# A change to a kernel

A Trainium2 kernel in Tile for eight cores. Each change is traced through the code before it is run; then its result is given, and at the end why.

## The inputs

From the reference program:

~~~python
kernel_name = 'mk_flamingo_gated_d1_seqx_r4_5b48bb'
~~~

The reference program's inputs, by name, type and shape, before any split over the cores:

~~~text
x: bfloat16 [4, 512, 512]
fside_BxS2xS2_0: bfloat16 [4, 512, 512]
ctx_1024: bfloat16 [4, 512, 256]
g_xattn: bfloat16 [1]
g_ffn: bfloat16 [1]
L0_ffn_gate_weight: bfloat16 [32, 512]
L0_ffn_gate_up_proj: bfloat16 [32, 384, 512]
L0_ffn_down_proj: bfloat16 [32, 512, 192]
~~~

## The kernel

This version passes the check below.

~~~python
from concourse import bass, mybir
from concourse.masks import make_identity
F32 = mybir.dt.float32
BF = mybir.dt.bfloat16
F16 = mybir.dt.float16
F32R = mybir.dt.float32r
ALU = mybir.AluOpType
AF = mybir.ActivationFunctionType
AX = mybir.AxisListType
EPS_Q = 1e-6
EPS_LN = 1e-5
QMAX = 127.0
MAGIC = 1536.0
CAP = 48
J = CAP // 16
NE = 32
EL = 4
def input_shard_spec():
    ab = ("core_a", "core_b")
    return {
        "x": (ab, "hbm", None),
        "fside_BxS2xS2_0": (ab, None, None),
        "ctx_1024": (ab, None, None),
        "L0_ffn_gate_up_proj": (("core_a", "core_b", "hbm"), None, None),
        "L0_ffn_down_proj": (("core_a", "core_b", "hbm"), None, None),
    }
def kernel(tc, ins, outs):
    nc = tc.nc
    with (
        nc.allow_low_precision(reason="bf16 matmul operands"),
        tc.sbuf_pool(name="sb", bufs=1) as sb,
        tc.sbuf_pool(name="sw", bufs=2) as sw,
        tc.psum_pool(name="pp", bufs=6) as pp,
        tc.psum_pool(name="pa", bufs=1) as pa,
    ):
        ET = mybir.EngineType
        with tc.manual_schedule(engines={ET.PE, ET.Activation, ET.DVE, ET.Pool}):
            emit(tc, nc, ins, outs, sb, sw, pp, pa)
def emit(tc, nc, ins, outs, sb, sw, pp, pa):
    V, S, G, T = nc.vector, nc.scalar, nc.gpsimd, nc.tensor
    def ps(shape, dt):
        return pp.tile(shape, dt, tag="mm", name="mm")
    fill_no = [0]
    def pf(shape, dt):
        fill_no[0] += 1
        return pa.tile(shape, dt, tag=f"acc{fill_no[0] % 2}", name="fill")
    ax_own = sb.tile([128, 4], F32, name="ax_own")
    ax_all = sb.tile([128, 8, 4], F32, name="ax_all")
    aa_own = sb.tile([128, 2], F32, name="aa_own")
    aa_all = sb.tile([128, 8, 2], F32, name="aa_all")
    snd = sb.tile([128, 2, 8, 8 * CAP], BF, name="snd")
    rcv = sb.tile([128, 2, 8, 8 * CAP], BF, name="rcv")
    ysnd = snd[:].rearrange("p h o f -> p (h o f)").rearrange("p (e j f) -> p e j f", e=EL, j=J)
    yrcv = sb.tile([128, EL, J, 512], BF, name="yrcv")
    x3 = sb.tile([128, 2, 512], BF, name="x3")
    xall = sb.tile([128, 2, 8, 512], BF, name="xall")
    x_sb = sb.tile([128, 2, 512], BF, name="x_sb")
    w_sb = sb.tile([128, 4, 512], BF, name="w_sb")
    dw_sb = sb.tile([128, 4, 256], BF, name="dw_sb")
    gw_sb = sb.tile([32, 512], BF, name="gw_sb")
    gx = sb.tile([128, 2], BF, name="gx")
    gup = sb.tile([128, EL, 3, 512], BF, name="gup")
    dwn = sb.tile([128, EL, 4, 192], BF, name="dwn")
    xd = ins["x"].rearrange("b t d -> (b t) d").rearrange("(t p) d -> t p d", p=128)
    wd_ = ins["fside_BxS2xS2_0"].rearrange("b t d -> (b t) d").rearrange("(r p) d -> p r d", p=128)
    cd = ins["ctx_1024"].rearrange("b t d -> (b t) d").rearrange("(r p) d -> p r d", p=128)
    nc.sync.dma_start(out=x_sb[:, 0], in_=xd[0])
    nc.scalar.dma_start(out=x_sb[:, 1], in_=xd[1])
    nc.sync.dma_start(out=w_sb[:], in_=wd_)
    nc.sync.dma_start(out=dw_sb[:], in_=cd)
    nc.sync.dma_start(out=gw_sb[:], in_=ins["L0_ffn_gate_weight"][:, :])
    gud = ins["L0_ffn_gate_up_proj"]
    for e in range(EL):
        nc.sync.dma_start(out=gup[:, e, 0], in_=gud[e, 0:128, :])
        nc.sync.dma_start(out=gup[:, e, 1], in_=gud[e, 192:320, :])
        nc.sync.dma_start(out=gup[0:64, e, 2], in_=gud[e, 128:192, :])
        nc.sync.dma_start(out=gup[64:128, e, 2], in_=gud[e, 320:384, :])
        nc.sync.dma_start(out=dwn[:, e], in_=ins["L0_ffn_down_proj"][e].rearrange("(m p) d -> p m d", p=128))
    nc.sync.dma_start(out=gx[:, 0:1], in_=ins["g_xattn"][None, :].to_broadcast([128, 1]))
    nc.sync.dma_start(out=gx[:, 1:2], in_=ins["g_ffn"][None, :].to_broadcast([128, 1]))
    idf = sb.tile([128, 128], F32, name="idf")
    idb = sb.tile([128, 128], BF, name="idb")
    idh = sb.tile([128, 128], F16, name="idh")
    dum = sb.tile([128, 4], F32, name="dum")
    mhalf = sb.tile([128, 4], F32, name="mhalf")
    half = sb.tile([128, 4], F32, name="half")
    V.memset(dum[:], 0.0)
    S.activation(dum[:, 1:2], dum[:, 0:1], AF.Silu)
    make_identity(nc, idf[:])
    V.memset(mhalf[:], -0.5)
    V.memset(half[:], 0.5)
    V.tensor_copy(idb[:], idf[:])
    V.tensor_copy(idh[:], idf[:])
    pid = nc.vector.partition_id()
    pb = nc.vector.snap((pid // 2) * 2)
    tri = sb.tile([128, 128], BF, name="tri")
    G.memset(tri[:], 0.0)
    G.affine_select(out=tri[:], in_=tri[:], compare_op=ALU.is_ge, fill=1.0, base=0, pattern=[[-1, 128]], channel_multiplier=1)
    onesb = sb.tile([128, 128], BF, name="onesb")
    G.memset(onesb[:], 1.0)
    onesf = sb.tile([128, 128], F32, name="onesf")
    G.memset(onesf[:], -1.0 / 512.0)
    iota = sb.tile([128, CAP, 8], BF, name="iota")
    G.iota(iota[:], pattern=[[1, CAP], [0, 8]], base=1, channel_multiplier=0, allow_small_or_imprecise_dtypes=True)
    lgb = sb.tile([128, 2, 41], F32, name="lgb")
    G.memset(lgb[:], -1e30)
    rst = sb.tile([128, 2, 41], F32, name="rst")
    G.memset(rst[:], 1.0)
    G.memset(rst[:, :, 32:33], 0.0)
    wgT = sb.tile([128, EL, 4, 384], BF, name="wgT")
    wdT = sb.tile([128, EL, 2, 512], BF, name="wdT")
    def unit_g(e, m):
        pt = pf([128, 4, 128], BF)
        for c in range(4):
            T.transpose(pt[:, c, :], gup[:, e, m, c * 128:(c + 1) * 128], idb[:])
        S.copy(wgT[:, e, :, m * 128:(m + 1) * 128], pt[:])
    def unit_d(e, hh):
        n = 128 if hh == 0 else 64
        pt = pf([n, 4, 128], BF)
        for m in range(4):
            T.transpose(pt[:, m, :], dwn[:, e, m, hh * 128:hh * 128 + n], idb[:])
        S.copy(wdT[0:n, e, hh, :], pt[:].rearrange("p a b -> p (a b)"))
    units = [(unit_g, e, m) for e in range(EL) for m in range(3)] + [(unit_d, e, hh) for e in range(EL) for hh in range(2)]
    def fill(n):
        for _ in range(n):
            if units:
                f, e, m = units.pop(0)
                f(e, m)
    def ln_tiles(nm):
        st = sb.tile([128, 2, 6], F32, name=nm + "st")
        mv = sb.tile([128, 2, 2], F32, name=nm + "mv")
        ve = sb.tile([128, 2], F32, name=nm + "ve")
        rstd = sb.tile([128, 2], F32, name=nm + "rstd")
        return st, mv, ve, rstd
    st1, mv, ve1, rstd = ln_tiles("l1")
    for t in range(2):
        V.bn_stats(st1[:, t, :], x_sb[:, t, :])
        V.bn_aggr(mv[:, t, :], st1[:, t, :])
    V.tensor_scalar(ve1[:], mv[:, :, 1], EPS_LN, None, ALU.add)
    G.tensor_tensor(rstd[:], ve1[:], mhalf[:, 0:2], ALU.pow)
    absw = sb.tile([128, 4, 512], BF, name="absw")
    absd = sb.tile([128, 4, 256], BF, name="absd")
    for r in range(2):
        S.activation(absw[:, 2 * r:2 * r + 2], w_sb[:, 2 * r:2 * r + 2], AF.Abs)
    S.activation(absd[:], dw_sb[:], AF.Abs)
    xnb = sb.tile([128, 2, 512], BF, name="xnb")
    for t in range(2):
        V.tensor_scalar(xnb[:, t, :], x_sb[:, t, :], mv[:, t, 0:1], rstd[:, t:t + 1], ALU.subtract, ALU.mult)
    pT = ps([128, 4, 256], BF)
    for t in range(2):
        for c in range(4):
            T.transpose(pT[:, c, t * 128:(t + 1) * 128], xnb[:, t, c * 128:(c + 1) * 128], idb[:])
    V.tensor_reduce(ax_own[:], pT[:], AX.X, ALU.max, apply_absolute_value=True)
    G8 = [list(range(8))]
    with tc.collective(
        replica_groups=G8,
        shared_outs=[ax_all[:], aa_all[:], rcv[:], yrcv[:], xall[:]],
        sems=10,
    ) as cc:
        sem = cc.sems
        def gather(own, alls, sm):
            inc = cc.remote_dma_broadcast_einops(alls[:], own[:], remote_sem=sm, repeat="R p f -> S p R f")
            cc.wait_inc(sm, inc, acquire=[alls[:]])
        def smooth(alls, rw, n, nm, mid):
            z = sb.tile([128, n], F32, name=nm + "z")
            s = sb.tile([128, n], F32, name=nm + "s")
            rs = sb.tile([128, n], F32, name=nm + "rs")
            V.scalar_tensor_tensor(z[:].unsqueeze(1), alls[:, bass.ds(pb, 1), :], EPS_Q, alls[:, bass.ds(pb + 1, 1), :], ALU.max, ALU.max)
            V.tensor_tensor(z[:], z[:], rw[:], ALU.mult)
            G.tensor_tensor(s[:], z[:], half[:, 0:n], ALU.pow)
            mid()
            V.tensor_scalar(s[:], s[:], EPS_Q, None, ALU.max)
            V.reciprocal(rs[:], s[:])
            return s, rs
        def bcast(dst, s, n):
            for c in range(n):
                T.matmul(dst[:, c * 128:(c + 1) * 128], s[:, c:c + 1].to_broadcast([128, 128]).bitcast(F32R), idf[:].bitcast(F32R),
                         start=True, stop=True)
        def colmax(absv, n, nm):
            c1 = sb.tile([128, 2, n * 128], BF, name=nm + "c1")
            c2 = sb.tile([128, n * 128], BF, name=nm + "c2")
            am = sb.tile([128, n], F32, name=nm + "am")
            rw = sb.tile([128, n], F32, name=nm + "rw")
            V.tensor_tensor(c1[:], absv[:, 0:2], absv[:, 2:4], ALU.max)
            V.tensor_tensor(c2[:], c1[:, 0], c1[:, 1], ALU.max)
            pW = ps([128, n, 128], BF)
            for c in range(n):
                T.transpose(pW[:, c, :], c2[:, c * 128:(c + 1) * 128], idb[:])
            V.tensor_reduce(am[:], pW[:], AX.X, ALU.max)
            V.tensor_scalar(am[:], am[:], EPS_Q, None, ALU.max)
            V.reciprocal(rw[:], am[:])
            return rw
        gather(ax_own, ax_all, sem[0])
        raw = colmax(absw[:], 4, "w")
        gwT = sb.tile([128, 4, 32], F32, name="gwT")
        pg = pf([128, 4, 32], BF)
        for c in range(4):
            T.transpose(pg[:, c, :], gw_sb[:, c * 128:(c + 1) * 128], idb[0:32, 0:32])
        S.copy(gwT[:], pg[:])
        pgs = pf([128, 32], F32)
        for c in range(4):
            T.matmul(pgs[:], onesf[:], gwT[:, c, :], start=c == 0, stop=c == 3)
        gws = sb.tile([128, 32], F32, name="gws")
        S.copy(gws[:], pgs[:])
        fill(3)
        rad = [None]
        def mid1():
            rad[0] = colmax(absd[:], 2, "d")
        s1, rs1 = smooth(ax_all, raw, 4, "s1", mid1)
        pS = ps([128, 512], F32)
        pR = ps([128, 512], F32)
        bcast(pS, s1, 4)
        bcast(pR, rs1, 4)
        Ssb = sb.tile([128, 512], F32, name="Ssb")
        S.copy(Ssb[:], pS[:])
        def row_scale(am, n, nm):
            sc = sb.tile([128, n], F32, name=nm + "sc")
            iv = sb.tile([128, n], F32, name=nm + "iv")
            V.tensor_scalar(sc[:], am, EPS_Q, 1.0 / QMAX, ALU.max, ALU.mult)
            V.reciprocal(iv[:], sc[:])
            return sc, iv
        xdT = sb.tile([128, 4, 256], BF, name="xdT")
        xs = sb.tile([128, 2, 512], F32, name="xs")
        xam = sb.tile([128, 2], F32, name="xam")
        xq = sb.tile([128, 2, 512], F16, name="xq")
        xdq = sb.tile([128, 2, 512], BF, name="xdq")
        ws = sb.tile([128, 4, 512], F32, name="ws")
        wam = sb.tile([128, 4], F32, name="wam")
        wsc = sb.tile([128, 4], F32, name="wsc")
        wiv = sb.tile([128, 4], F32, name="wiv")
        wqT = sb.tile([128, 4, 512], BF, name="wqT")
        def wmax(r):
            V.tensor_reduce(wam[:, r:r + 1], ws[:, r, :], AX.X, ALU.max, apply_absolute_value=True)
        def wrow(r):
            V.tensor_scalar(wsc[:, r:r + 1], wam[:, r:r + 1], EPS_Q, 1.0 / QMAX, ALU.max, ALU.mult)
            V.reciprocal(wiv[:, r:r + 1], wsc[:, r:r + 1])
        def wquant(r):
            q = sw.tile([128, 512], F16, name="wq")
            S.activation(q[:], ws[:, r, :], AF.Identity, bias=MAGIC, scale=wiv[:, r:r + 1])
            pt = ps([128, 4, 128], F16)
            for c in range(4):
                T.transpose(pt[:, c, :], q[:, c * 128:(c + 1) * 128], idh[:])
            return pt
        def wev(r, pt, eng):
            if eng == 0:
                V.tensor_scalar(wqT[:, :, r * 128:(r + 1) * 128], pt[:], -MAGIC, None, ALU.add)
            else:
                S.activation(wqT[:, :, r * 128:(r + 1) * 128], pt[:], AF.Identity, bias=-MAGIC)
        G.tensor_tensor(ws[:, 0, :], w_sb[:, 0, :], Ssb[:], ALU.mult)
        G.tensor_tensor(ws[:, 1, :], w_sb[:, 1, :], Ssb[:], ALU.mult)
        V.tensor_tensor(ws[:, 2, :], w_sb[:, 2, :], pS[:], ALU.mult)
        wmax(2)
        fill(2)
        for t in range(2):
            V.scalar_tensor_tensor(xs[:, t, :], x_sb[:, t, :], mv[:, t, 0:1], pR[:], ALU.subtract, ALU.mult)
            if t == 0:
                wrow(2)
                p2 = wquant(2)
            V.tensor_reduce(xam[:, t:t + 1], xs[:, t, :], AX.X, ALU.max, apply_absolute_value=True)
        wev(2, p2, 1)
        fill(1)
        wmax(0)
        V.tensor_tensor(xam[:], xam[:], rstd[:], ALU.mult)
        wrow(0)
        xsc, xiv = row_scale(xam[:], 2, "x")
        V.tensor_tensor(xiv[:], xiv[:], rstd[:], ALU.mult)
        p0 = wquant(0)
        V.tensor_tensor(ws[:, 3, :], w_sb[:, 3, :], pS[:], ALU.mult)
        for t in range(2):
            S.activation(xq[:, t, :], xs[:, t, :], AF.Identity, bias=MAGIC, scale=xiv[:, t:t + 1])
        wmax(3)
        px = []
        for t in range(2):
            V.tensor_scalar(xdq[:, t, :], xq[:, t, :], -MAGIC, xsc[:, t:t + 1], ALU.add, ALU.mult)
            pt = ps([128, 4, 128], BF)
            for c in range(4):
                T.transpose(pt[:, c, :], xdq[:, t, c * 128:(c + 1) * 128], idb[:])
            px.append(pt)
        wrow(3)
        wmax(1)
        wrow(1)
        p3 = wquant(3)
        wev(0, p0, 0)
        S.copy(xdT[:, :, 0:128], px[0][:])
        S.copy(xdT[:, :, 128:256], px[1][:])
        p1 = wquant(1)
        wev(3, p3, 1)
        wev(1, p1, 0)
        aT = sb.tile([128, 2, 256], F32, name="aT")
        for i in range(2):
            pG = ps([128, 256], F32)
            pU = ps([128, 256], F32)
            for (pp_, r) in (((pU, 2), (pG, 0)) if i == 0 else ((pU, 3), (pG, 1))):
                for k in range(4):
                    T.matmul(pp_[:], wqT[:, k, r * 128:(r + 1) * 128], xdT[:, k, :], start=k == 0, stop=k == 3)
            sg = sw.tile([128, 256], F32, name="sg")
            S.activation(sg[:], pG[:], AF.Silu, scale=wsc[:, i:i + 1])
            V.scalar_tensor_tensor(aT[:, i, :], pU[:], wsc[:, 2 + i:3 + i], sg[:], ALU.mult, ALU.mult)
            V.tensor_reduce(aa_own[:, i:i + 1], aT[:, i, :], AX.X, ALU.max, apply_absolute_value=True)
        gather(aa_own, aa_all, sem[1])
        G.tensor_tensor(gwT[:], gwT[:], gws[:].unsqueeze(1).to_broadcast([128, 4, 32]), ALU.add)
        tg = sb.tile([128, 2], F32, name="tg")
        S.activation(tg[:], gx[:], AF.Tanh)
        fill(5)
        s2, rs2 = smooth(aa_all, rad[0], 2, "s2", lambda: None)
        gwh = sb.tile([128, 4, 32], BF, name="gwh")
        gwl = sb.tile([128, 4, 32], BF, name="gwl")
        pS2 = ps([128, 256], F32)
        bcast(pS2, s2, 2)
        asT = sb.tile([128, 2, 256], F32, name="asT")
        for i in range(2):
            S.activation(asT[:, i, :], aT[:, i, :], AF.Copy, scale=rs2[:, i:i + 1])
        pA = ps([128, 2, 256], F32)
        for i in range(2):
            for t in range(2):
                T.transpose(pA[:, t, i * 128:(i + 1) * 128], asT[:, i, t * 128:(t + 1) * 128], idf[:])
        fill(1)
        dqT = sb.tile([128, 2, 512], BF, name="dqT")
        dss = sb.tile([128, 4, 256], F32, name="dss")
        dam = sb.tile([128, 4], F32, name="dam")
        dsc = sb.tile([128, 4], F32, name="dsc")
        div_ = sb.tile([128, 4], F32, name="div")
        ddq = sb.tile([128, 4, 256], BF, name="ddq")
        aam = sb.tile([128, 2], F32, name="aam")
        dq16 = sb.tile([128, 4, 256], F16, name="dq16")
        for hh in range(2):
            rr = slice(2 * hh, 2 * hh + 2)
            V.tensor_tensor(dss[:, rr], dw_sb[:, rr], pS2[:].unsqueeze(1).to_broadcast([128, 2, 256]), ALU.mult)
            V.tensor_reduce(dam[:, rr], dss[:, rr], AX.X, ALU.max, apply_absolute_value=True)
            V.tensor_scalar(dsc[:, rr], dam[:, rr], EPS_Q, 1.0 / QMAX, ALU.max, ALU.mult)
            V.reciprocal(div_[:, rr], dsc[:, rr])
            for r in (2 * hh, 2 * hh + 1):
                S.activation(dq16[:, r], dss[:, r], AF.Identity, bias=MAGIC, scale=div_[:, r:r + 1])
        G.tensor_copy(gwh[:], gwT[:])
        G.tensor_tensor(gwl[:], gwT[:], gwh[:], ALU.subtract)
        V.tensor_reduce(aam[:], pA[:], AX.X, ALU.max, apply_absolute_value=True)
        asc, aiv = row_scale(aam[:], 2, "a")
        aq = sb.tile([128, 2, 256], F16, name="aq")
        aqT = sb.tile([128, 2, 256], BF, name="aqT")
        pD = [ps([128, 2, 256], BF) for _ in range(2)]
        for r in range(4):
            V.tensor_scalar(ddq[:, r], dq16[:, r], -MAGIC, dsc[:, r:r + 1], ALU.add, ALU.mult)
            for c in range(2):
                T.transpose(pD[r // 2][:, c, (r % 2) * 128:(r % 2 + 1) * 128], ddq[:, r, c * 128:(c + 1) * 128], idb[:])
            if r == 1:
                S.copy(dqT[:, :, 0:256], pD[0][:])
        V.tensor_scalar(asc[:], asc[:], tg[:, 0:1], None, ALU.mult)
        for t in range(2):
            S.activation(aq[:, t, :], pA[:, t, :], AF.Identity, bias=MAGIC, scale=aiv[:, t:t + 1])
            pt = ps([128, 2, 128], F16)
            for c in range(2):
                T.transpose(pt[:, c, :], aq[:, t, c * 128:(c + 1) * 128], idh[:])
            V.tensor_scalar(aqT[:, :, t * 128:(t + 1) * 128], pt[:], -MAGIC, None, ALU.add)
        S.copy(dqT[:, :, 256:512], pD[1][:])
        S.activation(dum[:, 2:4], aq[:, :, 0], AF.Exp, scale=0.0)
        x2 = sb.tile([128, 2, 512], F32, name="x2")
        pOs = []
        for t in range(2):
            pO = ps([128, 512], F32)
            for k in range(2):
                T.matmul(pO[:], aqT[:, k, t * 128:(t + 1) * 128], dqT[:, k, :], start=k == 0, stop=k == 1)
            V.scalar_tensor_tensor(x2[:, t, :], pO[:], asc[:, t:t + 1], x_sb[:, t, :], ALU.mult, ALU.add)
        xh = sb.tile([128, 4, 256], BF, name="xh")
        xl = sb.tile([128, 4, 256], BF, name="xl")
        st2, mv2, ve2, rstd2 = ln_tiles("l2")
        pL = ps([128, 2, 32], F32)
        ptx = []
        for t in range(2):
            pt = ps([128, 4, 128], F32)
            for c in range(4):
                T.transpose(pt[:, c, :], x2[:, t, c * 128:(c + 1) * 128], idf[:])
            S.copy(xh[:, :, t * 128:(t + 1) * 128], pt[:])
            ptx.append(pt)
        for t in range(2):
            tt = slice(t * 128, (t + 1) * 128)
            V.bn_stats(st2[:, t, :], x2[:, t, :])
            V.bn_aggr(mv2[:, t, :], st2[:, t, :])
            if t == 1:
                V.tensor_scalar(ve2[:], mv2[:, :, 1], EPS_LN, None, ALU.add)
                G.tensor_tensor(rstd2[:], ve2[:], mhalf[:, 0:2], ALU.pow)
            V.tensor_tensor(xl[:, :, tt], ptx[t][:], xh[:, :, tt], ALU.subtract)
            for k in range(4):
                T.matmul(pL[:, t, :], xh[:, k, tt], gwh[:, k, :], start=k == 0, stop=False)
                T.matmul(pL[:, t, :], xh[:, k, tt], gwl[:, k, :], start=False, stop=False)
            for k in range(4):
                T.matmul(pL[:, t, :], xl[:, k, tt], gwh[:, k, :], start=False, stop=k == 3)
        x2n = sb.tile([128, 2, 512], BF, name="x2n")
        nmx = sb.tile([128, 2], F32, name="nmx")
        ex = sb.tile([128, 2, 41], F32, name="ex")
        V.tensor_copy(lgb[:, :, 0:32], pL[:])
        for t in range(2):
            V.max(lgb[:, t, 33:41], lgb[:, t, 0:32])
        V.scalar_tensor_tensor(nmx[:], lgb[:, :, 33], -1.0, rstd2[:], ALU.mult, ALU.mult)
        for t in range(2):
            S.activation(ex[:, t, :], lgb[:, t, :], AF.Exp, bias=nmx[:, t:t + 1], scale=rstd2[:, t:t + 1])
        S.activation(dum[:, 0:2], ex[:, :, 32], AF.Silu)
        for t in range(2):
            V.tensor_scalar(x2n[:, t, :], x2[:, t, :], mv2[:, t, 0:1], rstd2[:, t:t + 1], ALU.subtract, ALU.mult)
        fill(20)
        cuma = sb.tile([128, 2, 41], F32, name="cuma")
        fl = lambda ap: ap.rearrange("p t f -> p (t f)")
        V.tensor_tensor_scan(fl(cuma[:]), fl(rst[:]), fl(ex[:]), 0.0, ALU.mult, ALU.add)
        cum = cuma[:, :, 32:41]
        thr = sb.tile([128, 2], F32, name="thr")
        V.tensor_scalar(thr[:], cum[:, :, 8], 1e-12, 0.8, ALU.max, ALU.mult)
        kp = sb.tile([128, 2, 8], F32, name="kp")
        rep = sb.tile([128, 2, 32], F32, name="rep")
        cmb = sb.tile([128, 2, 32], F32, name="cmb")
        for t in range(2):
            V.scalar_tensor_tensor(kp[:, t, :], cum[:, t, 0:8], thr[:, t:t + 1], ex[:, t, 33:41], ALU.is_lt, ALU.mult)
        for t in range(2):
            V.match_replace(rep[:, t, :], kp[:, t, :], ex[:, t, 0:32], 0.0)
        msk = sb.tile([128, 2, 32], BF, name="msk")
        V.tensor_tensor(msk[:], ex[:, :, 0:32], rep[:], ALU.not_equal)
        pP = ps([128, 2, 32], F32)
        T.matmul(pP[:, 0, :], tri[:], msk[:, 0, :], start=True, stop=True)
        T.matmul(pP[:, 1, :], onesb[:], msk[:, 0, :], start=True, stop=False)
        T.matmul(pP[:, 1, :], tri[:], msk[:, 1, :], start=False, stop=True)
        G.tensor_tensor(cmb[:], ex[:, :, 0:32], rep[:], ALU.subtract)
        sk = sb.tile([128, 2], F32, name="sk")
        V.tensor_reduce(sk[:], kp[:], AX.X, ALU.add)
        vs = sb.tile([128, 2, EL, 8], BF, name="vs")
        for t in range(2):
            V.scalar_tensor_tensor(vs[:, t], pP[:, t, :].rearrange("p (o e) -> p e o", e=EL), 1.0,
                                   msk[:, t, :].rearrange("p (o e) -> p e o", e=EL), ALU.add, ALU.mult)
        P = sb.tile([128, 2, EL, CAP, 8], BF, name="P")
        PW = sb.tile([128, 2, EL, J, 128], BF, name="PW")
        wgt = sb.tile([128, 2, 32], F32, name="wgt")
        wv = wgt[:].rearrange("p t (o e) -> p t e o", e=EL)
        CT = sb.tile([128, EL, J, 2, 128], BF, name="CT")
        def onehot(e):
            for t in range(2):
                V.tensor_tensor(P[:, t, e], iota[:], vs[:, t, e].unsqueeze(1).to_broadcast([128, CAP, 8]), ALU.is_equal)
        def weigh(e):
            for t in range(2):
                G.tensor_tensor(PW[:, t, e].rearrange("p j (o s) -> p j s o", o=8), P[:, t, e].rearrange("p (j s) o -> p j s o", j=J),
                                wv[:, t, e].unsqueeze(1).unsqueeze(1).to_broadcast([128, J, 16, 8]), ALU.mult)
        sv = snd[:].rearrange("p h o (e c s) -> p h e c s o", e=2, c=4)
        rv = rcv[:].rearrange("p h o (e c s) -> p h e c o s", e=2, c=4)
        inc3 = [None]
        def dispatch(e):
            for c in range(4):
                pt = ps([128, CAP, 8], F32)
                for t in range(2):
                    T.matmul(pt[:], x2n[:, t, c * 128:(c + 1) * 128], P[:, t, e], start=t == 0, stop=t == 1)
                if c % 2 == 1:
                    V.tensor_copy(sv[:, e // 2, e % 2, c], pt[:])
                else:
                    S.copy(sv[:, e // 2, e % 2, c], pt[:])
        def send(h):
            inc3[0] = cc.remote_dma_broadcast_einops(rcv[:, h], snd[:, h], remote_sem=sem[2 + h], rearrange="R p S f -> S p R f")
        onehot(0)
        onehot(1)
        dispatch(0)
        V.tensor_scalar(sk[:], sk[:], 1e-12, None, ALU.max)
        V.reciprocal(sk[:], sk[:])
        V.tensor_scalar(sk[:], sk[:], tg[:, 1:2], None, ALU.mult)
        for t in range(2):
            G.tensor_scalar(wgt[:, t, :], cmb[:, t, :], sk[:, t:t + 1], None, ALU.mult)
        weigh(0)
        onehot(2)
        dispatch(1)
        send(0)
        weigh(1)
        onehot(3)
        dispatch(2)
        dispatch(3)
        weigh(2)
        send(1)
        cc.wait_inc(sem[2], inc3[0], acquire=[rcv[:, 0]])
        weigh(3)
        cc.wait_inc(sem[3], inc3[0], acquire=[rcv[:, 1]])
        acc = []
        pgu = {}
        def gmm(e, i):
            pt = ps([128, 8, CAP], F32)
            for c in range(4):
                T.matmul(pt[:], wgT[:, e, c, i * 128:(i + 1) * 128], rv[:, e // 2, e % 2, c], start=c == 0, stop=c == 3)
            pgu[e, i] = pt
        hs = {}
        jv = lambda ap: ap.rearrange("p r (j s) -> p r j s", j=J)
        def hidden(e, part):
            if part == 0:
                s_a = sw.tile([128, 8, CAP], BF, name="sa")
                h1 = sw.tile([128, J, 128], BF, name="h1")
                S.activation(s_a[:], pgu[e, 0][:], AF.Silu)
                V.tensor_tensor(h1[:].rearrange("p j (r s) -> p r j s", r=8), jv(s_a[:]), jv(pgu[e, 1][:]), ALU.mult)
                hs[e, 0] = h1
            else:
                s_c = sw.tile([64, 8, CAP], BF, name="scx")
                h2 = sw.tile([64, J, 128], BF, name="h2")
                S.activation(s_c[:], pgu[e, 2][0:64], AF.Silu)
                V.tensor_tensor(h2[:].rearrange("p j (r s) -> p r j s", r=8), jv(s_c[:]), jv(pgu[e, 2][64:128]), ALU.mult)
                hs[e, 1] = h2
        inc4 = [None]
        def down(e):
            for j in range(J):
                py = ps([128, 512], F32)
                T.matmul(py[:], hs[e, 0][:, j, :], wdT[:, e, 0, :], start=True, stop=False)
                T.matmul(py[:], hs[e, 1][:, j, :], wdT[0:64, e, 1, :], start=False, stop=True)
                if j % 2 == 0:
                    V.tensor_copy(ysnd[:, e, j, :], py[:])
                else:
                    S.copy(ysnd[:, e, j, :], py[:])
            inc4[0] = cc.remote_dma_broadcast_einops(yrcv[:, e], ysnd[:, e], remote_sem=sem[4 + e],
                                                     rearrange="R (S p) j f -> S (R p) j f", sizes={"p": 16})
        def ctrans(e):
            for j in range(J):
                pt = ps([128, 2, 128], BF)
                for t in range(2):
                    T.transpose(pt[:, t, :], PW[:, t, e, j, :], idb[:])
                if j % 2 == 0:
                    V.tensor_copy(CT[:, e, j], pt[:])
                else:
                    S.copy(CT[:, e, j], pt[:])
        def combine(e):
            cc.wait_inc(sem[4 + e], inc4[0], acquire=[yrcv[:, e]])
            if not acc:
                for t in range(2):
                    acc.append(pa.tile([128, 512], F32, tag=f"acc{t}", name=f"acc{t}"))
            for t in range(2):
                for j in range(J):
                    T.matmul(acc[t][:], CT[:, e, j, t, :], yrcv[:, e, j, :],
                             start=e == 0 and j == 0, stop=e == EL - 1 and j == J - 1)
        ctrans(0)
        for i in range(3):
            gmm(0, i)
        hidden(0, 0)
        hidden(0, 1)
        for e in range(EL):
            if e + 1 < EL:
                gmm(e + 1, 0)
                ctrans(e + 1)
            else:
                combine(0)
                combine(1)
            down(e)
            if e + 1 < EL:
                gmm(e + 1, 1)
                gmm(e + 1, 2)
                hidden(e + 1, 0)
                hidden(e + 1, 1)
        combine(2)
        combine(3)
        out = outs[0].rearrange("b t d -> (b t) d").rearrange("(r t p) d -> t p r d", t=2, p=128)
        for t in range(2):
            V.tensor_tensor(x3[:, t, :], acc[t][:], x2[:, t, :], ALU.add)
            inc5 = cc.remote_dma_broadcast_einops(xall[:, t], x3[:, t, :], remote_sem=sem[8 + t], repeat="R p f -> S p R f")
        for t in range(2):
            cc.wait_inc(sem[8 + t], inc5, acquire=[xall[:, t]])
        for t in range(2):
            nc.sync.dma_start(out=out[t], in_=xall[:, t])
~~~

## The check

Each version is built for the chip and then run in the instruction-level simulator with its race detector on. The run must end, and the outputs must be finite and agree with the reference within bounds. A version can fail by a data race, a semaphore race, a deadlock, NaN or inf, wrong values, a read of memory that it has not written, or a refusal by the build. The simulator fills memory that was never written with NaN and refuses most reads of bytes that still belong to an earlier tile. Tile gives a tile its slot at its first write; tiles of one tag take their slots in the order in which the code first writes them, while other ready work may be reordered; a deadlock over slots is found when the kernel is built.

## Change 1, to the kernel above

~~~diff
--- before.py
+++ after.py
@@ -120,6 +120,10 @@
         for m in range(4):
             T.transpose(pt[:, m, :], dwn[:, e, m, hh * 128:hh * 128 + n], idb[:])
         S.copy(wdT[0:n, e, hh, :], pt[:].rearrange("p a b -> p (a b)"))
+    h2s = [sb.tile([128, J, 128], BF, name=f"h2s{i}") for i in range(2)]
+    for i in range(2):
+        G.memset(h2s[i][:], 0.0)
+    G.memset(wdT[64:128, :, 1, :], 0.0)
     units = [(unit_g, e, m) for e in range(EL) for m in range(3)] + [(unit_d, e, hh) for e in range(EL) for hh in range(2)]
     def fill(n):
         for _ in range(n):
@@ -150,6 +154,10 @@
     for t in range(2):
         for c in range(4):
             T.transpose(pT[:, c, t * 128:(t + 1) * 128], xnb[:, t, c * 128:(c + 1) * 128], idb[:])
+    wc = sb.tile([128, 3, 512], BF, name="wc")
+    dc = sb.tile([128, 3, 256], BF, name="dc")
+    for i in range(2):
+        V.tensor_tensor(wc[:, i], absw[:, 2 * i], absw[:, 2 * i + 1], ALU.max)
     V.tensor_reduce(ax_own[:], pT[:], AX.X, ALU.max, apply_absolute_value=True)
     G8 = [list(range(8))]
     with tc.collective(
@@ -163,56 +171,55 @@
             cc.wait_inc(sm, inc, acquire=[alls[:]])
         def smooth(alls, rw, n, nm, mid):
             z = sb.tile([128, n], F32, name=nm + "z")
-            s = sb.tile([128, n], F32, name=nm + "s")
-            rs = sb.tile([128, n], F32, name=nm + "rs")
+            s = sb.tile([128, 2 * n], F32, name=nm + "s")
+            sh = sb.tile([128, 2 * n], BF, name=nm + "sh")
+            sl = sb.tile([128, 2 * n], BF, name=nm + "sl")
             V.scalar_tensor_tensor(z[:].unsqueeze(1), alls[:, bass.ds(pb, 1), :], EPS_Q, alls[:, bass.ds(pb + 1, 1), :], ALU.max, ALU.max)
             V.tensor_tensor(z[:], z[:], rw[:], ALU.mult)
-            G.tensor_tensor(s[:], z[:], half[:, 0:n], ALU.pow)
+            G.tensor_tensor(s[:, 0:n], z[:], half[:, 0:n], ALU.pow)
             mid()
-            V.tensor_scalar(s[:], s[:], EPS_Q, None, ALU.max)
-            V.reciprocal(rs[:], s[:])
-            return s, rs
-        def bcast(dst, s, n):
+            V.tensor_scalar(s[:, 0:n], s[:, 0:n], EPS_Q, None, ALU.max)
+            V.reciprocal(s[:, n:2 * n], s[:, 0:n])
+            V.tensor_copy(sh[:], s[:])
+            V.tensor_tensor(sl[:], s[:], sh[:], ALU.subtract)
+            return s, sh, sl
+        def bcast(dst, sh, sl, c0, n):
             for c in range(n):
-                T.matmul(dst[:, c * 128:(c + 1) * 128], s[:, c:c + 1].to_broadcast([128, 128]).bitcast(F32R), idf[:].bitcast(F32R),
-                         start=True, stop=True)
-        def colmax(absv, n, nm):
-            c1 = sb.tile([128, 2, n * 128], BF, name=nm + "c1")
-            c2 = sb.tile([128, n * 128], BF, name=nm + "c2")
-            am = sb.tile([128, n], F32, name=nm + "am")
-            rw = sb.tile([128, n], F32, name=nm + "rw")
-            V.tensor_tensor(c1[:], absv[:, 0:2], absv[:, 2:4], ALU.max)
-            V.tensor_tensor(c2[:], c1[:, 0], c1[:, 1], ALU.max)
+                o = dst[:, c * 128:(c + 1) * 128]
+                T.matmul(o, sh[:, c0 + c:c0 + c + 1].to_broadcast([128, 128]), idb[:], start=True, stop=False)
+                T.matmul(o, sl[:, c0 + c:c0 + c + 1].to_broadcast([128, 128]), idb[:], start=False, stop=True)
+        def colT(c2, n):
             pW = ps([128, n, 128], BF)
             for c in range(n):
                 T.transpose(pW[:, c, :], c2[:, c * 128:(c + 1) * 128], idb[:])
+            return pW
+        def colinv(pW, n, nm):
+            am = sb.tile([128, n], F32, name=nm + "am")
+            rw = sb.tile([128, n], F32, name=nm + "rw")
             V.tensor_reduce(am[:], pW[:], AX.X, ALU.max)
             V.tensor_scalar(am[:], am[:], EPS_Q, None, ALU.max)
             V.reciprocal(rw[:], am[:])
             return rw
-        gather(ax_own, ax_all, sem[0])
-        raw = colmax(absw[:], 4, "w")
-        gwT = sb.tile([128, 4, 32], F32, name="gwT")
-        pg = pf([128, 4, 32], BF)
-        for c in range(4):
-            T.transpose(pg[:, c, :], gw_sb[:, c * 128:(c + 1) * 128], idb[0:32, 0:32])
-        S.copy(gwT[:], pg[:])
-        pgs = pf([128, 32], F32)
-        for c in range(4):
-            T.matmul(pgs[:], onesf[:], gwT[:, c, :], start=c == 0, stop=c == 3)
-        gws = sb.tile([128, 32], F32, name="gws")
-        S.copy(gws[:], pgs[:])
-        fill(3)
+        V.tensor_tensor(wc[:, 2], wc[:, 0], wc[:, 1], ALU.max)
+        pWT = colT(wc[:, 2], 4)
+        for i in range(2):
+            V.tensor_tensor(dc[:, i], absd[:, 2 * i], absd[:, 2 * i + 1], ALU.max)
+        V.tensor_tensor(dc[:, 2], dc[:, 0], dc[:, 1], ALU.max)
+        pDT = colT(dc[:, 2], 2)
+        fill(5)
+        raw = colinv(pWT, 4, "w")
         rad = [None]
         def mid1():
-            rad[0] = colmax(absd[:], 2, "d")
-        s1, rs1 = smooth(ax_all, raw, 4, "s1", mid1)
+            rad[0] = colinv(pDT, 2, "d")
+        _, sh1, sl1 = smooth(ax_all, raw, 4, "s1", mid1)
         pS = ps([128, 512], F32)
         pR = ps([128, 512], F32)
-        bcast(pS, s1, 4)
-        bcast(pR, rs1, 4)
+        pS_ = ps([128, 512], F32)
+        bcast(pS, sh1, sl1, 0, 4)
+        bcast(pS_, sh1, sl1, 0, 4)
+        bcast(pR, sh1, sl1, 4, 4)
         Ssb = sb.tile([128, 512], F32, name="Ssb")
-        S.copy(Ssb[:], pS[:])
+        S.copy(Ssb[:], pS_[:])
         def row_scale(am, n, nm):
             sc = sb.tile([128, n], F32, name=nm + "sc")
             iv = sb.tile([128, n], F32, name=nm + "iv")
@@ -234,9 +241,14 @@
         def wrow(r):
             V.tensor_scalar(wsc[:, r:r + 1], wam[:, r:r + 1], EPS_Q, 1.0 / QMAX, ALU.max, ALU.mult)
             V.reciprocal(wiv[:, r:r + 1], wsc[:, r:r + 1])
-        def wquant(r):
+        def wq_(r, eng):
             q = sw.tile([128, 512], F16, name="wq")
-            S.activation(q[:], ws[:, r, :], AF.Identity, bias=MAGIC, scale=wiv[:, r:r + 1])
+            if eng == 1:
+                S.activation(q[:], ws[:, r, :], AF.Identity, bias=MAGIC, scale=wiv[:, r:r + 1])
+            else:
+                V.tensor_scalar(q[:], ws[:, r, :], wiv[:, r:r + 1], MAGIC, ALU.mult, ALU.add)
+            return q
+        def wtr(q):
             pt = ps([128, 4, 128], F16)
             for c in range(4):
                 T.transpose(pt[:, c, :], q[:, c * 128:(c + 1) * 128], idh[:])
@@ -246,29 +258,31 @@
                 V.tensor_scalar(wqT[:, :, r * 128:(r + 1) * 128], pt[:], -MAGIC, None, ALU.add)
             else:
                 S.activation(wqT[:, :, r * 128:(r + 1) * 128], pt[:], AF.Identity, bias=-MAGIC)
-        G.tensor_tensor(ws[:, 0, :], w_sb[:, 0, :], Ssb[:], ALU.mult)
-        G.tensor_tensor(ws[:, 1, :], w_sb[:, 1, :], Ssb[:], ALU.mult)
+        for r in (0, 3, 1):
+            G.tensor_tensor(ws[:, r, :], w_sb[:, r, :], Ssb[:], ALU.mult)
+        fill(2)
         V.tensor_tensor(ws[:, 2, :], w_sb[:, 2, :], pS[:], ALU.mult)
+        V.scalar_tensor_tensor(xs[:, 0, :], x_sb[:, 0, :], mv[:, 0, 0:1], pR[:], ALU.subtract, ALU.mult)
         wmax(2)
-        fill(2)
-        for t in range(2):
-            V.scalar_tensor_tensor(xs[:, t, :], x_sb[:, t, :], mv[:, t, 0:1], pR[:], ALU.subtract, ALU.mult)
-            if t == 0:
-                wrow(2)
-                p2 = wquant(2)
+        V.scalar_tensor_tensor(xs[:, 1, :], x_sb[:, 1, :], mv[:, 1, 0:1], pR[:], ALU.subtract, ALU.mult)
+        wrow(2)
+        q2 = wq_(2, 1)
+        p2 = wtr(q2)
+        for t in range(2):
             V.tensor_reduce(xam[:, t:t + 1], xs[:, t, :], AX.X, ALU.max, apply_absolute_value=True)
         wev(2, p2, 1)
-        fill(1)
         wmax(0)
         V.tensor_tensor(xam[:], xam[:], rstd[:], ALU.mult)
         wrow(0)
         xsc, xiv = row_scale(xam[:], 2, "x")
         V.tensor_tensor(xiv[:], xiv[:], rstd[:], ALU.mult)
-        p0 = wquant(0)
-        V.tensor_tensor(ws[:, 3, :], w_sb[:, 3, :], pS[:], ALU.mult)
+        q0 = wq_(0, 1)
+        p0 = wtr(q0)
+        wmax(3)
         for t in range(2):
             S.activation(xq[:, t, :], xs[:, t, :], AF.Identity, bias=MAGIC, scale=xiv[:, t:t + 1])
-        wmax(3)
+        wev(0, p0, 0)
+        wrow(3)
         px = []
         for t in range(2):
             V.tensor_scalar(xdq[:, t, :], xq[:, t, :], -MAGIC, xsc[:, t:t + 1], ALU.add, ALU.mult)
@@ -276,45 +290,64 @@
             for c in range(4):
                 T.transpose(pt[:, c, :], xdq[:, t, c * 128:(c + 1) * 128], idb[:])
             px.append(pt)
-        wrow(3)
+        q3 = wq_(3, 1)
         wmax(1)
         wrow(1)
-        p3 = wquant(3)
-        wev(0, p0, 0)
         S.copy(xdT[:, :, 0:128], px[0][:])
         S.copy(xdT[:, :, 128:256], px[1][:])
-        p1 = wquant(1)
-        wev(3, p3, 1)
-        wev(1, p1, 0)
+        q1 = wq_(1, 0)
         aT = sb.tile([128, 2, 256], F32, name="aT")
-        for i in range(2):
-            pG = ps([128, 256], F32)
-            pU = ps([128, 256], F32)
-            for (pp_, r) in (((pU, 2), (pG, 0)) if i == 0 else ((pU, 3), (pG, 1))):
-                for k in range(4):
-                    T.matmul(pp_[:], wqT[:, k, r * 128:(r + 1) * 128], xdT[:, k, :], start=k == 0, stop=k == 3)
+        def gu(r):
+            pt = ps([128, 256], F32)
+            for k in range(4):
+                T.matmul(pt[:], wqT[:, k, r * 128:(r + 1) * 128], xdT[:, k, :], start=k == 0, stop=k == 3)
+            return pt
+        def act(i, pG, pU):
             sg = sw.tile([128, 256], F32, name="sg")
             S.activation(sg[:], pG[:], AF.Silu, scale=wsc[:, i:i + 1])
             V.scalar_tensor_tensor(aT[:, i, :], pU[:], wsc[:, 2 + i:3 + i], sg[:], ALU.mult, ALU.mult)
             V.tensor_reduce(aa_own[:, i:i + 1], aT[:, i, :], AX.X, ALU.max, apply_absolute_value=True)
+        p3 = wtr(q3)
+        p1 = wtr(q1)
+        pG0 = gu(0)
+        pU0 = gu(2)
+        wev(3, p3, 1)
+        wev(1, p1, 0)
+        act(0, pG0, pU0)
+        pU1 = gu(3)
+        pG1 = gu(1)
+        act(1, pG1, pU1)
         gather(aa_own, aa_all, sem[1])
-        G.tensor_tensor(gwT[:], gwT[:], gws[:].unsqueeze(1).to_broadcast([128, 4, 32]), ALU.add)
+        fill(3)
+        gwT = sb.tile([128, 4, 32], F32, name="gwT")
+        pg = pf([128, 4, 32], BF)
+        for c in range(4):
+            T.transpose(pg[:, c, :], gw_sb[:, c * 128:(c + 1) * 128], idb[0:32, 0:32])
+        S.copy(gwT[:], pg[:])
+        pgs = pf([128, 32], F32)
         tg = sb.tile([128, 2], F32, name="tg")
         S.activation(tg[:], gx[:], AF.Tanh)
-        fill(5)
-        s2, rs2 = smooth(aa_all, rad[0], 2, "s2", lambda: None)
+        fill(1)
+        s2, sh2, sl2 = smooth(aa_all, rad[0], 2, "s2", lambda: None)
+        gws = sb.tile([128, 32], F32, name="gws")
         gwh = sb.tile([128, 4, 32], BF, name="gwh")
         gwl = sb.tile([128, 4, 32], BF, name="gwl")
         pS2 = ps([128, 256], F32)
-        bcast(pS2, s2, 2)
+        pS2_ = ps([128, 256], F32)
+        bcast(pS2, sh2, sl2, 0, 2)
+        bcast(pS2_, sh2, sl2, 0, 2)
         asT = sb.tile([128, 2, 256], F32, name="asT")
         for i in range(2):
-            S.activation(asT[:, i, :], aT[:, i, :], AF.Copy, scale=rs2[:, i:i + 1])
+            S.activation(asT[:, i, :], aT[:, i, :], AF.Copy, scale=s2[:, 2 + i:3 + i])
+        Ssb2 = sb.tile([128, 256], F32, name="Ssb2")
+        S.copy(Ssb2[:], pS2_[:])
         pA = ps([128, 2, 256], F32)
         for i in range(2):
             for t in range(2):
                 T.transpose(pA[:, t, i * 128:(i + 1) * 128], asT[:, i, t * 128:(t + 1) * 128], idf[:])
-        fill(1)
+        for c in range(4):
+            T.matmul(pgs[:], onesf[:], gwT[:, c, :], start=c == 0, stop=c == 3)
+        S.copy(gws[:], pgs[:])
         dqT = sb.tile([128, 2, 512], BF, name="dqT")
         dss = sb.tile([128, 4, 256], F32, name="dss")
         dam = sb.tile([128, 4], F32, name="dam")
@@ -323,36 +356,55 @@
         ddq = sb.tile([128, 4, 256], BF, name="ddq")
         aam = sb.tile([128, 2], F32, name="aam")
         dq16 = sb.tile([128, 4, 256], F16, name="dq16")
-        for hh in range(2):
-            rr = slice(2 * hh, 2 * hh + 2)
-            V.tensor_tensor(dss[:, rr], dw_sb[:, rr], pS2[:].unsqueeze(1).to_broadcast([128, 2, 256]), ALU.mult)
-            V.tensor_reduce(dam[:, rr], dss[:, rr], AX.X, ALU.max, apply_absolute_value=True)
-            V.tensor_scalar(dsc[:, rr], dam[:, rr], EPS_Q, 1.0 / QMAX, ALU.max, ALU.mult)
-            V.reciprocal(div_[:, rr], dsc[:, rr])
-            for r in (2 * hh, 2 * hh + 1):
-                S.activation(dq16[:, r], dss[:, r], AF.Identity, bias=MAGIC, scale=div_[:, r:r + 1])
-        G.tensor_copy(gwh[:], gwT[:])
-        G.tensor_tensor(gwl[:], gwT[:], gwh[:], ALU.subtract)
-        V.tensor_reduce(aam[:], pA[:], AX.X, ALU.max, apply_absolute_value=True)
-        asc, aiv = row_scale(aam[:], 2, "a")
         aq = sb.tile([128, 2, 256], F16, name="aq")
         aqT = sb.tile([128, 2, 256], BF, name="aqT")
+        asc = sb.tile([128, 2], F32, name="asc")
+        aiv = sb.tile([128, 2], F32, name="aiv")
+        G.tensor_tensor(dss[:, 2:4], dw_sb[:, 2:4], Ssb2[:].unsqueeze(1).to_broadcast([128, 2, 256]), ALU.mult)
+        V.tensor_tensor(dss[:, 0:2], dw_sb[:, 0:2], pS2[:].unsqueeze(1).to_broadcast([128, 2, 256]), ALU.mult)
+        V.tensor_reduce(dam[:, 0:2], dss[:, 0:2], AX.X, ALU.max, apply_absolute_value=True)
+        V.tensor_reduce(aam[:], pA[:], AX.X, ALU.max, apply_absolute_value=True)
+        V.tensor_scalar(dsc[:, 0:2], dam[:, 0:2], EPS_Q, 1.0 / QMAX, ALU.max, ALU.mult)
+        V.tensor_scalar(asc[:], aam[:], EPS_Q, 1.0 / QMAX, ALU.max, ALU.mult)
+        V.reciprocal(div_[:, 0:2], dsc[:, 0:2])
+        V.reciprocal(aiv[:], asc[:])
+        V.tensor_reduce(dam[:, 2:4], dss[:, 2:4], AX.X, ALU.max, apply_absolute_value=True)
+        S.activation(dq16[:, 0], dss[:, 0], AF.Identity, bias=MAGIC, scale=div_[:, 0:1])
+        S.activation(dq16[:, 1], dss[:, 1], AF.Identity, bias=MAGIC, scale=div_[:, 1:2])
+        for t in range(2):
+            S.activation(aq[:, t, :], pA[:, t, :], AF.Identity, bias=MAGIC, scale=aiv[:, t:t + 1])
+        V.tensor_scalar(dsc[:, 2:4], dam[:, 2:4], EPS_Q, 1.0 / QMAX, ALU.max, ALU.mult)
+        V.tensor_scalar(ddq[:, 0], dq16[:, 0], -MAGIC, dsc[:, 0:1], ALU.add, ALU.mult)
+        V.reciprocal(div_[:, 2:4], dsc[:, 2:4])
+        V.tensor_scalar(ddq[:, 1], dq16[:, 1], -MAGIC, dsc[:, 1:2], ALU.add, ALU.mult)
+        V.tensor_scalar(asc[:], asc[:], tg[:, 0:1], None, ALU.mult)
+        V.tensor_scalar(dq16[:, 2], dss[:, 2], div_[:, 2:3], MAGIC, ALU.mult, ALU.add)
+        S.activation(dq16[:, 3], dss[:, 3], AF.Identity, bias=MAGIC, scale=div_[:, 3:4])
+        V.tensor_scalar(ddq[:, 2], dq16[:, 2], -MAGIC, dsc[:, 2:3], ALU.add, ALU.mult)
         pD = [ps([128, 2, 256], BF) for _ in range(2)]
-        for r in range(4):
-            V.tensor_scalar(ddq[:, r], dq16[:, r], -MAGIC, dsc[:, r:r + 1], ALU.add, ALU.mult)
+        pq = []
+        def dtr(r):
             for c in range(2):
                 T.transpose(pD[r // 2][:, c, (r % 2) * 128:(r % 2 + 1) * 128], ddq[:, r, c * 128:(c + 1) * 128], idb[:])
-            if r == 1:
-                S.copy(dqT[:, :, 0:256], pD[0][:])
-        V.tensor_scalar(asc[:], asc[:], tg[:, 0:1], None, ALU.mult)
-        for t in range(2):
-            S.activation(aq[:, t, :], pA[:, t, :], AF.Identity, bias=MAGIC, scale=aiv[:, t:t + 1])
+        dtr(0)
+        dtr(1)
+        for t in range(2):
             pt = ps([128, 2, 128], F16)
             for c in range(2):
                 T.transpose(pt[:, c, :], aq[:, t, c * 128:(c + 1) * 128], idh[:])
-            V.tensor_scalar(aqT[:, :, t * 128:(t + 1) * 128], pt[:], -MAGIC, None, ALU.add)
+            pq.append(pt)
+        S.copy(dqT[:, :, 0:256], pD[0][:])
+        V.tensor_scalar(ddq[:, 3], dq16[:, 3], -MAGIC, dsc[:, 3:4], ALU.add, ALU.mult)
+        dtr(2)
+        dtr(3)
+        for t in range(2):
+            V.tensor_scalar(aqT[:, :, t * 128:(t + 1) * 128], pq[t][:], -MAGIC, None, ALU.add)
         S.copy(dqT[:, :, 256:512], pD[1][:])
         S.activation(dum[:, 2:4], aq[:, :, 0], AF.Exp, scale=0.0)
+        G.tensor_tensor(gwT[:], gwT[:], gws[:].unsqueeze(1).to_broadcast([128, 4, 32]), ALU.add)
+        G.tensor_copy(gwh[:], gwT[:])
+        G.tensor_tensor(gwl[:], gwT[:], gwh[:], ALU.subtract)
+        fill(2)
         x2 = sb.tile([128, 2, 512], F32, name="x2")
         pOs = []
         for t in range(2):
@@ -371,6 +423,7 @@
                 T.transpose(pt[:, c, :], x2[:, t, c * 128:(c + 1) * 128], idf[:])
             S.copy(xh[:, :, t * 128:(t + 1) * 128], pt[:])
             ptx.append(pt)
+        fill(3)
         for t in range(2):
             tt = slice(t * 128, (t + 1) * 128)
             V.bn_stats(st2[:, t, :], x2[:, t, :])
@@ -396,7 +449,6 @@
         S.activation(dum[:, 0:2], ex[:, :, 32], AF.Silu)
         for t in range(2):
             V.tensor_scalar(x2n[:, t, :], x2[:, t, :], mv2[:, t, 0:1], rstd2[:, t:t + 1], ALU.subtract, ALU.mult)
-        fill(20)
         cuma = sb.tile([128, 2, 41], F32, name="cuma")
         fl = lambda ap: ap.rearrange("p t f -> p (t f)")
         V.tensor_tensor_scan(fl(cuma[:]), fl(rst[:]), fl(ex[:]), 0.0, ALU.mult, ALU.add)
@@ -460,6 +512,7 @@
         weigh(0)
         onehot(2)
         dispatch(1)
+        fill(20)
         send(0)
         weigh(1)
         onehot(3)
@@ -488,16 +541,16 @@
                 hs[e, 0] = h1
             else:
                 s_c = sw.tile([64, 8, CAP], BF, name="scx")
-                h2 = sw.tile([64, J, 128], BF, name="h2")
+                h2 = h2s[e % 2]
                 S.activation(s_c[:], pgu[e, 2][0:64], AF.Silu)
-                V.tensor_tensor(h2[:].rearrange("p j (r s) -> p r j s", r=8), jv(s_c[:]), jv(pgu[e, 2][64:128]), ALU.mult)
+                V.tensor_tensor(h2[0:64].rearrange("p j (r s) -> p r j s", r=8), jv(s_c[:]), jv(pgu[e, 2][64:128]), ALU.mult)
                 hs[e, 1] = h2
         inc4 = [None]
         def down(e):
             for j in range(J):
                 py = ps([128, 512], F32)
                 T.matmul(py[:], hs[e, 0][:, j, :], wdT[:, e, 0, :], start=True, stop=False)
-                T.matmul(py[:], hs[e, 1][:, j, :], wdT[0:64, e, 1, :], start=False, stop=True)
+                T.matmul(py[:], hs[e, 1][:, j, :], wdT[:, e, 1, :], start=False, stop=True)
                 if j % 2 == 0:
                     V.tensor_copy(ysnd[:, e, j, :], py[:])
                 else:
~~~

### Trace

1. Hunks in order.
 - h2s: two [128, J, 128] BF tiles, zeroed by G. `wdT[64:128, :, 1, :]` is zeroed by G.
 - `wc`, `dc` tiles and two V maxima over `absw`.
 - Prelude of the collective: `smooth`, `bcast` and `colmax` are rewritten (BF hi/lo split, `colT`, `colinv`). The block from `gather(ax_own, ax_all, sem[0])` to `fill(3)` is removed. `pS_` is added under tag "mm".
 - `wquant` is split into `wq_` and `wtr`; rows 0, 3, 1 are scaled on G; the order of `wmax`, `wev` and `wrow` changes.
 - Gate and up products become `gu` and `act`; `gwT`, `pg`, `pgs` move after `gather(aa_own, aa_all, sem[1])`; `pS2_` and `Ssb2` are added.
 - The down-projection quantization is reordered, with `pq`; the gwh/gwl work moves later.
 - Fill counts move; `fill(20)` goes after `dispatch(1)`.
 - `hidden` and `down` use h2s with 128 rows.

2. h2s and wdT. Question: are rows 64 to 127 written before the K=128 matmul reads them? `G.memset(h2s[i][:], 0.0)` covers all rows, and `V.tensor_tensor(h2[0:64]...)` rewrites only the lower half. `G.memset(wdT[64:128, :, 1, :], 0.0)` covers every e, while `unit_d` with hh=1 writes `wdT[0:64, e, 1, :]`. The products of the upper half are 0 times 0. Expert e=2 reuses h2s[0], and Tile orders that write after the matmuls of e=0. Closed.

3. wc and dc. `absw` is written in halves by S before the V maxima; `wc[:, 2]` comes from `wc[:, 0]` and `wc[:, 1]`. `dc` follows the same form from `absd`. Each transpose source [128, 128] BF goes into a BF PSUM tile, 4 x 128 x 2 = 1024 bytes, inside a bank. Closed.

4. The smooth helper. It reads `alls[:, bass.ds(pb, 1), :]` and `alls[:, bass.ds(pb + 1, 1), :]`, with `alls = ax_all` on the first call. Question: who writes `ax_all`? In the kernel before the change, `gather(ax_own, ax_all, sem[0])` stood just ahead of `raw = colmax(...)`. It did two things: `cc.remote_dma_broadcast_einops(alls[:], own[:], remote_sem=sm, ...)` and `cc.wait_inc(sm, inc, acquire=[alls[:]])`.

5. The search for its replacement. The hunk header gives 55 new lines, and the context plus added lines of that hunk count to 55: three of context up to `z`, then through `return rw` at line 32, `wc[:, 2]` at 33, `raw = colinv` at 40, the smooth call at 44 and `row_scale` at 53 to 55. No gather call is among them. The second hunk writes `ax_own` with `V.tensor_reduce(ax_own[:], pT[:], ...)` and adds only maxima before it. The remaining hunks keep one gather, `gather(aa_own, aa_all, sem[1])`. The sends after it write `rcv`, `yrcv` and `xall`, never `ax_all`. No memset names `ax_all`.

6. Consequence. `ax_all` appears in `shared_outs`, which declares it as a target but shows no stored bytes. `sem[0]` is neither incremented nor awaited, so nothing waits for ever on it. The first call `smooth(ax_all, raw, 4, "s1", mid1)` has V read two rows of four values per partition that no instruction on any core has written. On all cores `pb` picks a pair such as 0, 1 or 6, 7, and all eight rows are equally empty. The simulator holds NaN there. If the NaN survives the max, it enters `z`, then `s`, `sh`, `sl`, `pS` and all quantized rows. The origin is a read of unwritten memory, met on every schedule.

7. The hi/lo broadcast. `sh` and `sl` are both BF; the product with `idb` under start=True and then start=False is one group per 128 columns, and the groups run one after another. A later start clears bits over the whole bank, but the earlier column groups are finished by then, and the Trainium skill's PSUM page says only bits are cleared, not data. Closed.

8. Slots of tag "mm", six. First writes run pT, pWT, pDT, pS, pS_, pR. The next, p2, needs pT's slot, freed by the `ax_own` reduction. p0 needs pWT, freed by `colinv`. px[0] needs pDT, freed in mid1. px[1] needs pS, whose last reader is ws row 2. p3 needs pS_, freed by `Ssb`; p1 needs pR, freed by xs. pG0 needs p2, freed by `wev(2, p2, 1)`; pU0 needs p0, freed by `wev(0, p0, 0)` before. pU1 and pG1 need px[0] and px[1], freed by the S copies. No cycle.

9. Tags acc0 and acc1. fill(5), fill(2) and fill(3) take numbers 1 to 10; pg is 11 (acc1), pgs 12 (acc0), fill(1) is 13 (acc1), and the next fill(2) begins at 14 (acc0), after `S.copy(gws[:], pgs[:])`. Units used are 5+2+3+1+2+3 = 16 of 20, and `fill(20)` finishes the rest before the experts. Closed.

10. Tag "wq", two slots: q2, q0, q3, q1. q3 needs p2's transposes and q1 needs p0's; both are issued on T beforehand. Closed.

11. Down projection. pS2, pS2_, pA, pD[0], pD[1], pq[0], pq[1] make seven; the seventh takes pS2's slot, free after `dss[:, 0:2]`. dq16 rows 0, 1, 3 come from S and row 2 from V, each before its ddq. G reads only `Ssb2` in SBUF, not PSUM. `gwh` and `gwl` precede the pL matmuls. Closed.

12. Forecast. One fault stands, certain on every schedule: the removed exchange leaves `ax_all` unwritten while `smooth` still reads it. The NaN that may follow is its effect, so the unwritten read ranks first.

Verdict before the run: it reads memory that it has not written, or goes out of bounds (chance of passing: 3 in 100).

### Result

The version read memory that it had not written, or went out of bounds.

~~~text
concourse.bass_interp.WorkerFailure: Worker process crashed during simulation: 1 (exit code 1), 2 (exit code 1), 3 (exit code 1), 4 (exit code 1), 5 (exit code 1), 6 (exit code 1), 7 (exit code 1), 8 (exit code 1)
Worker 1 raised RuntimeError: Attempt to read data for sbuf tensor ax_all_109 (id: 7) accessed memory that's uninitialized
(The other workers' errors are in this exception's `raised`, and on stderr.)
~~~

## Trying a fix

Steps 4 to 6 found this fault: every worker from 1 to 8 fails, and worker 1 names the tensor ax_all_109, the `ax_all` of those steps. The repair must supply the exchange on `sem[0]`; placing it before the column maxima leaves the reordered work intact.

~~~diff
--- before.py
+++ after.py
@@ -201,4 +201,5 @@
             V.reciprocal(rw[:], am[:])
             return rw
+        gather(ax_own, ax_all, sem[0])
         V.tensor_tensor(wc[:, 2], wc[:, 0], wc[:, 1], ALU.max)
         pWT = colT(wc[:, 2], 4)
~~~

The broadcast fills all eight rows of `ax_all`, and the declared count makes the first read in `smooth` wait for it. The send follows the write of `ax_own` and takes no PSUM slot; `sem[0]` has no other user. The main risk is a second fault hidden behind the early crash, such as a slot cycle or a deviation from the bf16 split; the slot orders of steps 8 to 10 hold, so that risk is small. Chance of passing: 92 in 100.

The patched version passed the check.

The run confirms that the exchange was what the change lacked; the patched version was not run on a chip. The patch cures the fault: `ax_all` has its writer and its acquire again, and no order is added beyond what the kernel had before the change. It gives up no part of the change. The gather could also stand just before `raw = colinv(pWT, 4, "w")`, since only `smooth` reads `ax_all`.

## Why change 1 failed

By the check's own rule, a version can fail by a read of memory that it has not written. `wait_inc` declares a gain and holds this core's later accesses to the acquired buffer, so deleting it together with the send leaves nothing to hang on. Before the change the gather stood ahead of `smooth` and supplied both the bytes and the wait; the change removes it while `smooth` still reads `ax_all`. By the code, a chip would be harmed too: the smoothing scale would come from whatever SBUF held (not run).

The trace in hindsight. The forecast before the first run was right. Steps 4 to 6 decided it; step 5's count of 55 new lines holds on recounting.

Step 3 is false in "Each transpose source [128, 128] BF goes into a BF PSUM tile, 4 x 128 x 2 = 1024 bytes": that is `pWT`, while `pDT` has 2 x 128 x 2 = 512 bytes. Both fit a bank. Step 11 is false in "G reads only `Ssb2` in SBUF": its `dss` product also reads `dw_sb`, and G later reads `gwT`, `gws` and `gwh`, all SBUF. Step 11 also lists `pD[1]` before `pq[0]` and `pq[1]`: by first write `pD[1]` is the seventh, because `dtr(2)` comes after the transposes into both `pq` tiles. The slot it needs is still free after `dss[:, 0:2]`.

The slot and fill counts of steps 8 to 10 hold, including 16 of 20 units. The first result settles that the empty `ax_all` is met before any NaN in an output. The patched version keeps the places closed in steps 2, 3 and 7 to 11, and it passed.

To carry over. When a change removes or regroups a block that holds a cross-core gather, search the new code for the writer of every buffer that is still read; an entry in `shared_outs` writes nothing.
